# A change to a kernel

A Trainium2 kernel in Tile. Each change is traced through the code before it is run; then its result is given, and at the end why.

## The inputs

The reference program's inputs, by name, type and shape:

~~~text
x: float32 [3125, 256]
src: int32 [103125]
dst: int32 [103125]
edge_attr_16: float32 [103125, 16]
edge_attr_4: float32 [103125, 4]
L0_gnn_Wp: float32 [256, 256]
L0_gnn_a_src: float32 [1, 8, 32]
L0_gnn_a_trg: float32 [1, 8, 32]
L0_gnn_Wskip: float32 [256, 256]
L0_gnn_bias: float32 [256]
L0_mix_Wqkv: float32 [256, 768]
L0_mix_Wproj: float32 [256, 256]
L0_mix_bproj: float32 [256]
L0_mix_ln_g: float32 [256]
L0_mix_ln_b: float32 [256]
L0_mix_Wg1: float32 [256, 64]
L0_mix_bg1: float32 [64]
L0_mix_Wg2: float32 [64, 256]
L0_mix_bg2: float32 [256]
L0_ffn_gamma: float32 [256]
L0_ffn_beta: float32 [256]
L0_ffn_Wr: float32 [256, 8]
L0_ffn_br: float32 [8]
L0_ffn_W1: float32 [8, 256, 512]
L0_ffn_b1: float32 [8, 512]
L0_ffn_W2: float32 [8, 512, 256]
L0_ffn_b2: float32 [8, 256]
L1_gnn_W1: float32 [4, 64, 256]
L1_gnn_a1: float32 [4, 128]
L1_gnn_W2: float32 [256, 256]
L1_gnn_a2: float32 [512]
L1_mix_Wq: float32 [256, 256]
L1_mix_Wk: float32 [256, 256]
L1_mix_Wv: float32 [256, 256]
L1_mix_Wm: float32 [256, 256]
L1_mix_W1: float32 [512, 512]
L1_mix_W2: float32 [512, 256]
L1_mix_g1: float32 [256]
L1_mix_b1: float32 [256]
L1_mix_g2: float32 [256]
L1_mix_b2: float32 [256]
L1_ffn_sW1: float32 [256, 256]
L1_ffn_sb1: float32 [256]
L1_ffn_sW2: float32 [256, 128]
L1_ffn_sb2: float32 [128]
L1_ffn_sW3: float32 [128, 256]
L1_ffn_sb3: float32 [256]
L1_ffn_eW1: float32 [4, 256, 128]
L1_ffn_eb1: float32 [4, 128]
L1_ffn_eW2: float32 [4, 128, 64]
L1_ffn_eb2: float32 [4, 64]
L1_ffn_eW3: float32 [4, 64, 256]
L1_ffn_eb3: float32 [4, 256]
L1_ffn_gW: float32 [256, 4]
L1_ffn_gb: float32 [4]
L2_gnn_W: float32 [256, 256]
L2_gnn_att_src: float32 [4, 64]
L2_gnn_att_dst: float32 [4, 64]
L2_gnn_bias: float32 [256]
L2_gnn_gamma: float32 [256]
L2_gnn_beta: float32 [256]
L2_mix_Wq: float32 [256, 256]
L2_mix_Wkv: float32 [512, 256]
L2_mix_Wproj: float32 [256, 256]
L2_mix_bproj: float32 [256]
L2_ffn_Wr: float32 [256, 8]
L2_ffn_br: float32 [8]
L2_ffn_W1: float32 [8, 256, 256]
L2_ffn_b1: float32 [8, 256]
L2_ffn_g1: float32 [8, 256]
L2_ffn_be1: float32 [8, 256]
L2_ffn_m1: float32 [8, 256]
L2_ffn_v1: float32 [8, 256]
L2_ffn_W2: float32 [8, 256, 256]
L2_ffn_b2: float32 [8, 256]
L2_ffn_g2: float32 [8, 256]
L2_ffn_be2: float32 [8, 256]
L2_ffn_m2: float32 [8, 256]
L2_ffn_v2: float32 [8, 256]
L2_ffn_Wo: float32 [8, 256, 256]
L2_ffn_bo: float32 [8, 256]
L3_gnn_W_n: float32 [256, 256]
L3_gnn_attn_l: float32 [8, 32, 4]
L3_gnn_attn_r: float32 [8, 32, 4]
L3_gnn_attn_m: float32 [8, 16, 4]
L3_mix_kln_weight: float32 [8, 1, 32]
L3_mix_kln_bias: float32 [8, 1, 32]
L3_mix_vln_weight: float32 [8, 1, 32]
L3_mix_vln_bias: float32 [8, 1, 32]
L3_ffn_W1: float32 [256, 1024]
L3_ffn_b1: float32 [1024]
L3_ffn_Wg: float32 [1024, 8]
L3_ffn_bg: float32 [8]
L3_ffn_Wd: float32 [8, 1024, 256]
L3_ffn_bd: float32 [8, 256]
~~~

## The kernel

This version passes the check below. Parts that the changes do not touch are left out, as marked.

~~~python
from contextlib import ExitStack
import numpy as np
import concourse.bacc as bacc
import concourse.bass as bass
import concourse.tile as tile
from concourse import mybir
from concourse.bass_utils import run_bass_kernel_spmd
F32 = mybir.dt.float32
BF16 = mybir.dt.bfloat16
I32 = mybir.dt.int32
U8 = mybir.dt.uint8
AF = mybir.ActivationFunctionType
OP = mybir.AluOpType
AX = mybir.AxisListType
PSUM = bass.MemoryType.PSUM
DRAM = bass.MemoryType.DRAM
P = 128
N = 3125
TP = 125
NT = N // TP
C = 256
KC = C // P
NE = 806
EP = P * NE
CH = 13
NCH = NE // CH
HI = 25
# ... lines 28 to 31 left out
GN = 5
NG = N // GN
SEG = 256
ROW = 32
NR = EP // ROW
KEYS = HI * GN
SC = 8
NQ = 202
MARGIN = 4
GROUPS = [(0, 4), (4, 4), (8, 4), (12, 4), (16, 3), (19, 3), (22, 3)]
def dview(ap, offset, dims):
    return bass.AP(tensor=ap.tensor, offset=ap.offset + offset, ap=[list(d) for d in dims])
class Net:
    def __init__(self, ctx, tc, ins):
# ... lines 46 to 49 left out
        self.dram = ctx.enter_context(tc.tile_pool(name="dram", bufs=1, space=DRAM))
        c = self.const
        d = c.tile([P, P], F32, name="freeminuspart")
        nc.gpsimd.iota(d, pattern=[[1, P]], base=0, channel_multiplier=-1, allow_small_or_imprecise_dtypes=True)
        self.ident = c.tile([P, P], F32, name="ident")
        nc.vector.tensor_scalar(self.ident, d, 0.0, None, op0=OP.is_equal)
        self.below = c.tile([P, P], F32, name="below")
        nc.vector.tensor_scalar(self.below, d, 0.0, None, op0=OP.is_lt)
        self.above = c.tile([P, P], F32, name="above")
        nc.vector.tensor_scalar(self.above, d, 0.0, None, op0=OP.is_gt)
        self.iota = c.tile([P, P], F32, name="iota")
        nc.gpsimd.iota(self.iota, pattern=[[1, P]], base=0, channel_multiplier=0, allow_small_or_imprecise_dtypes=True)
        self.iota_p = c.tile([P, 1], F32, name="iota_p")
        nc.gpsimd.iota(self.iota_p, pattern=[[1, 1]], base=0, channel_multiplier=1, allow_small_or_imprecise_dtypes=True)
        self.ones = c.tile([P, P], F32, name="ones")
# ... lines 65 to 67 left out
    def sort_edges(self):
# ... lines 69 to 71 left out
        with ExitStack() as s:
# ... lines 73 to 83 left out
            lo = c.tile([P, NE], F32, name="lo")
            hi = c.tile([P, NE], F32, name="hi")
# ... lines 86 to 117 left out
            for i, a in enumerate((off, cnt)):
                p_t = ps.tile([HI, P], F32, name="p_em")
# ... lines 120 to 124 left out
            for k in range(NCH):
                cs = slice(k * CH, (k + 1) * CH)
                row = w.tile([P, CH * P], I32, name="row")
# ... lines 128 to 136 left out
                oh_t = w.tile([P, CH, P], F32, name="oh_t")
# ... lines 138 to 140 left out
                p_q = ps.tile([P, CH, HI], F32, name="p_q")
# ... lines 142 to 159 left out
                base = w.tile([P, CH], F32, name="base")
# ... lines 161 to 175 left out
    def graph(self):
# ... lines 177 to 188 left out
        with ExitStack() as s:
# ... lines 190 to 220 left out
            node = w.tile([TP, NT], F32, name="node_n")
# ... lines 222 to 242 left out
    def transposed(self, psum, out, src, scale=None, shift=None):
        nc = self.nc
        for i, (t0, nt) in enumerate(GROUPS):
            for k in range(KC):
                p = psum.tile([P, 4, TP], F32, name="p_tr")
                for t in range(nt):
                    nc.tensor.transpose(p[:, t, :], src[:, t0 + t, k * P:(k + 1) * P], self.ident[:TP, :TP])
                o = out[:, k, t0 * TP:(t0 + nt) * TP]
                q = p[:, :nt, :].rearrange("p t n -> p (t n)")
                if scale is not None:
                    nc.vector.tensor_scalar(o, q, scale[:, k:k + 1], shift[:, k:k + 1], op0=OP.mult, op1=OP.add)
                elif (i + k) % 2:
                    nc.vector.tensor_copy(o, q)
                else:
                    nc.scalar.activation(o, q, AF.Copy)
# ... lines 258 to 276 left out
    def gnn_nodes(self, name, xT, H, EC):
        nc, tc = self.nc, self.tc
        D = C // H
        HW = H * (D + 1)
# ... lines 281 to 309 left out
        with tc.tile_pool(name="zero", bufs=1) as c:
# ... lines 311 to 319 left out
    def gnn_edges(self, name, H, EC, slope, masked=False):
        nc, tc = self.nc, self.tc
        D = C // H
        HW = H * (D + 1)
# ... lines 324 to 329 left out
        with ExitStack() as s:
# ... lines 331 to 334 left out
            nc.gpsimd.indirect_dma_start(out=head, out_offset=None, in_=self.etab,
                                         in_offset=bass.IndirectOffsetOnAxis(ap=self.head_i, axis=0))
            z0 = ex0 = m0 = None
            for k in range(NCH):
                cs = slice(k * CH, (k + 1) * CH)
                z = w.tile([P, CH, W], F32, name="z_edge")
                for j in range(CH):
                    nc.gpsimd.indirect_dma_start(
                        out=z[:, j, :], out_offset=None, in_=self.table,
                        in_offset=bass.IndirectOffsetOnAxis(ap=self.src[:, k * CH + j:k * CH + j + 1], axis=0))
# ... lines 345 to 399 left out
            row = c.tile([P, HW + H], F32, name="carry_row")
# ... lines 401 to 419 left out
    def gnn_gather(self, att, sums, carry, H, eps=None, loop_slope=None):
        nc, tc = self.nc, self.tc
        D = C // H
        HW = H * (D + 1)
        G = 5
        with ExitStack() as s:
# ... lines 426 to 431 left out
            for t0 in range(0, NT, G):
                ts = slice(t0, t0 + G)
                both = [w.tile([TP, G, HW + H], F32, name=f"g{i}") for i in range(2)]
                for t in range(G):
                    for g, rows, at in zip(both, (sums, carry), (self.last_i, self.carry_i)):
                        nc.gpsimd.indirect_dma_start(
                            out=g[:, t, :], out_offset=None, in_=rows,
                            in_offset=bass.IndirectOffsetOnAxis(ap=at[:, t0 + t:t0 + t + 1], axis=0))
# ... lines 440 to 470 left out
            if eps is not None:
# ... lines 472 to 477 left out
                p_t = ps.tile([TP, TP], F32, name="p_gt")
# ... lines 479 to 511 left out
    def row(self, pool, name, parts=TP):
# ... lines 513 to 524 left out
    def layernorm(self, out, src):
        nc = self.nc
        with self.tc.tile_pool(name="ln", bufs=2) as w:
            mv = w.tile([TP, NT, 2], F32, name="mv")
            for t in range(NT):
                st = w.tile([TP, nc.vector.BN_STATS_DIM], F32, name="bn_st", bufs=4)
                nc.vector.bn_stats(st, src[:, t, :])
                nc.vector.bn_aggr(mv[:, t, :], st)
            rstd = w.tile([TP, NT], F32, name="rstd")
            nc.scalar.activation(rstd, mv[:, :, 1], AF.Sqrt, bias=self.eps5[:TP], scale=1.0)
            nc.vector.reciprocal(rstd, rstd)
            for t in range(NT):
                nc.vector.tensor_scalar(out[:, t, :], src[:, t, :], mv[:, t, 0:1], rstd[:, t:t + 1],
                                        op0=OP.subtract, op1=OP.mult)
    def first_max(self, pool, v, tag):
        nc = self.nc
        _, n, E = v.shape
        back = pool.tile([TP, E], F32, name="back")
        nc.vector.tensor_scalar(back, self.iota[:TP, :E], float(E), None, op0=OP.subtract)
        back_b = back[:, None, :].to_broadcast([TP, n, E])
        mx = pool.tile([TP, n], F32, name="mx_" + tag)
        nc.vector.tensor_reduce(mx, v, AX.X, OP.max)
        one = pool.tile([TP, n, E], F32, name="one_" + tag)
        nc.vector.tensor_tensor(one, v, mx[:, :, None].to_broadcast([TP, n, E]), OP.is_equal)
        nc.vector.tensor_mul(one, one, back_b)
        at = pool.tile([TP, n], F32, name="at_" + tag)
        nc.vector.tensor_reduce(at, one, AX.X, OP.min)
        nc.vector.tensor_tensor(one, back_b, at[:, :, None].to_broadcast([TP, n, E]), OP.is_equal)
        return mx, one
    def top2(self, pool, v):
        nc = self.nc
        _, n, E = v.shape
# ... lines 557 to 563 left out
        w1 = pool.tile([TP, n], F32, name="w1")
        nc.vector.tensor_scalar(w1, w2, 1.0, None, op0=OP.add)
# ... lines 566 to 571 left out
    def softmax(self, pool, v):
        nc = self.nc
        _, n, E = v.shape
        mx = pool.tile([TP, n], F32, name="sm_max")
        nc.vector.tensor_reduce(mx, v, AX.X, OP.max)
        p = pool.tile([TP, n, E], F32, name="sm")
        nc.vector.tensor_sub(p, v, mx[:, :, None].to_broadcast([TP, n, E]))
        nc.scalar.activation(p, p, AF.Exp)
        nc.vector.tensor_reduce(mx, p, AX.X, OP.add)
        nc.vector.reciprocal(mx, mx)
        nc.vector.tensor_mul(p, p, mx[:, :, None].to_broadcast([TP, n, E]))
        return p
    def scores(self, pool, psum, xT, n, w, b):
        nc = self.nc
        E = w.shape[-1]
        kn = xT.shape[1]
        p = psum.tile([TP, n, E], F32, name="p_score", bufs=1)
        for t in range(n):
            self.mm(p[:, t, :], [(xT[:, k, t * TP:(t + 1) * TP], w[:, k, :]) for k in range(kn)])
        v = pool.tile([TP, n, E], F32, name="score")
        nc.vector.tensor_add(v, p, b[:, None, :].to_broadcast([TP, n, E]))
        return v
    def add_weighted_biases(self, pool, psum, x, wf, b):
        nc = self.nc
        _, n, E = wf.shape
        for t in range(n):
            p = psum.tile([E, TP], F32, name="p_tr")
            nc.tensor.transpose(p, wf[:, t, :], self.ident[:TP, :TP])
            wt = pool.tile([E, TP], F32, name="wf_t")
            nc.vector.tensor_copy(wt, p)
            q = psum.tile([TP, C], F32, name="p_y")
            nc.tensor.matmul(q, wt, b, start=True, stop=True)
            nc.vector.tensor_add(x[:, t, :], x[:, t, :], q)
    def mm(self, p, pairs):
        for i, (a, b) in enumerate(pairs):
            self.nc.tensor.matmul(p, a, b, start=(i == 0), stop=(i == len(pairs) - 1))
    def elu_plus_1(self, pool, out, p, tag):
        nc = self.nc
        shape = list(out.shape)
# ... lines 611 to 666 left out
                    p = ps.tile([TP, C], F32, name="p_tr")
# ... lines 668 to 690 left out
                    p = ps.tile([P, 512], F32, name="p_tr")
# ... lines 692 to 700 left out
        with self.tc.tile_pool(name="elu", bufs=2) as w:
# ... lines 702 to 705 left out
    def gnn0_out(self, x, xT, att):
        nc, tc = self.nc, self.tc
        with ExitStack() as s:
# ... lines 709 to 711 left out
            bias = self.row(c, "L0_gnn_bias", parts=1)
# ... lines 713 to 717 left out
    def ffn0_weights(self, c):
        nc = self.nc
        E = 8
        w1 = self.experts(c, "L0_ffn_W1", E, C)
        w2 = self.experts(c, "L0_ffn_W2", E, 512)
        b1 = self.vecs(c, "L0_ffn_b1", E, 512)
# ... lines 724 to 729 left out
    def ffn0(self, x, xn, xT, weights):
        nc, tc = self.nc, self.tc
        E, F = 8, 4
        with ExitStack() as s:
# ... lines 734 to 736 left out
            w1, w2, b1, b2, wr, br, g, b = weights
# ... lines 738 to 748 left out
                        p = ps.tile([P, 512], F32, name="p_tr")
# ... lines 750 to 752 left out
                        q = ps.tile([TP, C], F32, name="p_y")
# ... lines 754 to 756 left out
    def linear_attention(self, c, w, ps, ps1, xT, wq, wk, wv, v_scale, finish, out):
# ... lines 758 to 777 left out
        for t0, nt in GROUPS:
            n = nt * TP
            cs = slice(t0 * TP, t0 * TP + n)
            for m in range(KC):
# ... lines 782 to 785 left out
                p_n = ps.tile([P, 512], F32, name="p_num", bufs=1)
# ... lines 787 to 791 left out
    def mix1(self, x, xn, xT):
        nc, tc = self.nc, self.tc
        with ExitStack() as s:
# ... lines 795 to 799 left out
            w1 = self.weight(c, "L1_mix_W1", rows=512)
            w2 = self.weight(c, "L1_mix_W2", rows=512)
            g1, b1 = self.vec(c, "L1_mix_g1"), self.vec(c, "L1_mix_b1")
# ... lines 803 to 826 left out
                    p = ps.tile([TP, C], F32, name="p_tr")
# ... lines 828 to 836 left out
        with self.tc.tile_pool(name="elu", bufs=2) as w:
# ... lines 838 to 840 left out
    def ffn1_weights(self, c):
        nc = self.nc
        E = 4
        s1, s2, s3 = (self.weight(c, f"L1_ffn_sW{i}", rows=r) for i, r in ((1, 256), (2, 256), (3, 128)))
# ... lines 845 to 854 left out
    def ffn1(self, x, xn, xT, weights):
        nc, tc = self.nc, self.tc
        E = 4
        with ExitStack() as s:
# ... lines 859 to 861 left out
            s1, s2, s3, sb1, sb2, sb3, e1, e2, e3, eb1, eb2, eb3, gw, gb = weights
# ... lines 863 to 871 left out
                    p = ps.tile([P, 512], F32, name="p_tr")
# ... lines 873 to 875 left out
                p = ps.tile([P, 512], F32, name="p_tr")
# ... lines 877 to 879 left out
                    q = ps.tile([TP, C], F32, name="p_y")
# ... lines 881 to 883 left out
                    p = ps.tile([P, 512], F32, name="p_tr")
# ... lines 885 to 892 left out
                        q = ps.tile([TP, C], F32, name="p_y")
# ... lines 894 to 896 left out
    def gnn2_out(self, x, xn, att):
        nc, tc = self.nc, self.tc
        with tc.tile_pool(name="g2", bufs=1) as c:
            bias, gamma, beta = (self.row(c, "L2_gnn_" + n) for n in ("bias", "gamma", "beta"))
# ... lines 901 to 926 left out
    def ffn2_weights(self, c):
        nc = self.nc
        E = 8
        w1, w2, wo = (self.experts(c, "L2_ffn_" + n, E, C) for n in ("W1", "W2", "Wo"))
# ... lines 931 to 946 left out
    def ffn2(self, x, xn, xT, weights):
        nc, tc = self.nc, self.tc
        E = 8
        with ExitStack() as s:
# ... lines 951 to 953 left out
            w1, w2, wo, bo, wr, br, norms = weights
# ... lines 955 to 967 left out
                            p = ps.tile([P, 512], F32, name="p_tr")
# ... lines 969 to 972 left out
                        q = ps.tile([TP, C], F32, name="p_y")
# ... lines 974 to 976 left out
    def mix3(self, x, xn, xT):
        nc, tc = self.nc, self.tc
        H, D = 8, 32
# ... lines 980 to 1019 left out
    def ffn3_weights(self, c):
        nc = self.nc
        E, F = 8, 8
        wd = c.tile([P, F, E, C], F32, name="w_d")
        for e in range(E):
            (nc.sync if e % 2 else nc.scalar).dma_start(wd[:, :, e, :], self.ins["L3_ffn_Wd"][e].rearrange("(k p) f -> p k f", p=P))
        w1 = self.weight(c, "L3_ffn_W1")
        b1 = self.vec(c, "L3_ffn_b1", rows=1024)
        wg, bg = self.weight(c, "L3_ffn_Wg", rows=1024), self.row(c, "L3_ffn_bg")
        bd = c.tile([E, C], F32, name="bd")
        nc.sync.dma_start(bd, self.ins["L3_ffn_bd"])
        return wd, w1, b1, wg, bg, bd
    def ffn3(self, x, xn, xT, weights, out):
        nc, tc = self.nc, self.tc
        E, F = 8, 8
        with ExitStack() as s:
            w = s.enter_context(tc.tile_pool(name="f3w", bufs=2))
            ps = s.enter_context(tc.tile_pool(name="f3p", bufs=2, space=PSUM))
            wd, w1, b1, wg, bg, bd = weights
            self.layernorm(xn, x)
            self.transposed(ps, xT, xn)
            for t0, nt in GROUPS:
                n = nt * TP
                cs = slice(t0 * TP, t0 * TP + n)
                h = w.tile([P, F, 512], F32, name="h", bufs=1)
                for f in range(F):
                    p = ps.tile([P, 512], F32, name="p_tr")
                    self.mm(p[:, :n], [(w1[:, k, f * P:(f + 1) * P], xT[:, k, cs]) for k in range(KC)])
                    nc.scalar.activation(h[:, f, :n], p[:, :n], AF.Gelu, bias=b1[:, f:f + 1], scale=1.0)
                prob = self.softmax(w, self.scores(w, ps, h, nt, wg, bg))
                _, one = self.first_max(w, prob, "1")
                nc.vector.tensor_mul(one, one, prob)
                self.add_weighted_biases(w, ps, x[:, t0:t0 + nt, :], one, bd)
                for t in range(nt):
                    for e in range(0, E, 2):
                        q = ps.tile([TP, 2, C], F32, name="p_y")
                        self.mm(q.rearrange("p e f -> p (e f)"),
                                [(h[:, f, t * TP:(t + 1) * TP], wd[:, f, e:e + 2, :].rearrange("p e f -> p (e f)")) for f in range(F)])
                        for i in range(2):
                            nc.vector.scalar_tensor_tensor(x[:, t0 + t, :], q[:, i, :], one[:, t, e + i:e + i + 1],
                                                           x[:, t0 + t, :], op0=OP.mult, op1=OP.add)
                nc.sync.dma_start(out[:, t0:t0 + nt, :], x[:, t0:t0 + nt, :])
    def begin_layer(self, x, xn, xT):
        self.layernorm(xn, x)
        with self.tc.tile_pool(name="xt_p", bufs=2, space=PSUM) as ps:
            self.transposed(ps, xT, xn)
    def attend(self, name, xT, H, EC, slope, masked=False):
        self.gnn_nodes(name, xT, H, EC)
        return self.gnn_edges(name, H, EC, slope, masked)
class Dense(Net):
    def prepare(self, pool, xT):
# ... lines 1071 to 1073 left out
        with ExitStack() as s:
# ... lines 1075 to 1084 left out
            at = w.tile([TP, GN], F32, name="at")
# ... lines 1086 to 1092 left out
            for b in range(GN):
                nc.gpsimd.indirect_dma_start(out=seg[:, b, :], out_offset=None, in_=ins["segments"],
                                             in_offset=bass.IndirectOffsetOnAxis(ap=at_i[:, b:b + 1], axis=0))
            lo = w.tile([TP, GN, SEG], F32, name="seg_lo")
# ... lines 1097 to 1115 left out
            nc.vector.tensor_reduce(size, own, AX.X, OP.add)
            nc.vector.tensor_reduce(found[:TP, 0:1], size, AX.X, OP.add)
            large = w.tile([TP, GN], F32, name="large")
            nc.vector.tensor_scalar(large, size, 254.0, 1e6, op0=OP.is_gt, op1=OP.mult)
            more = w.tile([TP, 1], F32, name="more")
            nc.vector.tensor_reduce(more, large, AX.X, OP.add)
# ... lines 1122 to 1124 left out
            above, under = w.tile([P, NE], F32, name="col_lo"), w.tile([P, NE], F32, name="col_hi")
            for t in range(NT):
                c0, c1 = self.columns(t)
                nc.gpsimd.memset(under[:, c0:], float((t + 1) * TP))
            for t in reversed(range(NT)):
                c0, c1 = self.columns(t)
                nc.gpsimd.memset(above[:, :c1], float(t * TP))
            nc.vector.tensor_tensor(above, dst, above, OP.is_ge)
            nc.vector.tensor_tensor(under, dst, under, OP.is_lt)
            nc.vector.tensor_mul(above, above, under)
            nc.vector.tensor_reduce(found[:, 1:2], above, AX.X, OP.add)
            p_f = ps.tile([1, 2], F32, name="p_f")
            nc.tensor.matmul(p_f, self.ones[:, 0:1], found, start=True, stop=True)
            gw = self.gnn_weight(w, ps, "g0", 8)
            ends = w.tile([16, 2, len(GROUPS)], F32, name="ends")
            for i, (t0, nt) in enumerate(GROUPS):
                p = ps.tile([16, 512], F32, name="p_e")
                self.mm(p[:, :nt * TP], [(gw[:, k, C:], xT[:, k, t0 * TP:(t0 + nt) * TP]) for k in range(KC)])
                nc.vector.tensor_reduce(ends[:, 0, i:i + 1], p[:, :nt * TP], AX.X, OP.max)
                nc.vector.tensor_reduce(ends[:, 1, i:i + 1], p[:, :nt * TP], AX.X, OP.min)
            both = w.tile([16, 2], F32, name="both_ends")
            nc.vector.tensor_reduce(both[:, 0:1], ends[:, 0, :], AX.X, OP.max)
            nc.vector.tensor_reduce(both[:, 1:2], ends[:, 1, :], AX.X, OP.min)
            edge = w.tile([1, 2], F32, name="edge")
            for i, op in enumerate((OP.max, OP.min)):
                p = ps.tile([1, 16], F32, name="p_e")
                nc.tensor.transpose(p, both[:, i:i + 1], self.ident[:16, :16])
# ... lines 1152 to 1154 left out
                nc.vector.tensor_reduce(edge[:, i:i + 1], e[:, :8], AX.X, op)
            ok = w.tile([1, 4], F32, name="ok_f")
            nc.vector.tensor_scalar(ok[:, :2], p_f, float(NED), None, op0=OP.is_equal)
# ... lines 1158 to 1164 left out
    def counts(self):
        nc, tc = self.nc, self.tc
        self.count_d = self.dram.tile([NS, P, N], U8, name="count_d")
        B = 20
        with ExitStack() as s:
            c = s.enter_context(tc.tile_pool(name="cnt", bufs=1))
            w = s.enter_context(tc.tile_pool(name="cntw", bufs=2))
            ps = s.enter_context(tc.tile_pool(name="cntp", bufs=3, space=PSUM))
            by_edge = []
            for i, name in enumerate(("lo_t", "key_t")):
# ... lines 1175 to 1177 left out
                for b in range(GN):
                    p = ps.tile([P, 2, TP], F32, name="p_t")
                    for i in range(2):
                        nc.tensor.transpose(p[:, i, :], x[:, b, i * P:(i + 1) * P], self.ident[:TP, :TP])
                    nc.scalar.activation(t[:, b * TP:(b + 1) * TP, :], p.rearrange("p i g -> p g i"), AF.Copy)
# ... lines 1183 to 1185 left out
            nc.vector.tensor_copy(is_lo, self.iota[:, :, None].to_broadcast([P, P, 2 * B]))
# ... lines 1187 to 1189 left out
            for g0 in range(0, NG, B):
                n = min(B, NG - g0)
                ohs = []
                for x, ref, K, name in ((lo_t, is_lo, P, "oh_lo"), (key_t, is_key, KEYS, "oh_key")):
                    oh = w.tile([P, K, 2 * B], BF16, name=name)
                    v = x[:, g0:g0 + n, :].rearrange("p g i -> p (g i)")
                    nc.vector.tensor_tensor(oh[:, :, :2 * n], v[:, None, :].to_broadcast([P, K, 2 * n]),
                                            ref[:, :, :2 * n], OP.is_equal)
                    ohs.append(oh)
                oh_lo, oh_key = ohs
                at = g0 * GN % 500
                if at == 0:
                    stage = w.tile([P, NS, 500], U8, name="stage")
                for u in range(0, n, 4):
# ... lines 1204 to 1209 left out
                    o = stage[:, :, at + u * GN:at + (u + m) * GN]
                    nc.scalar.activation(o.rearrange("p t (g d) -> p t g d", d=GN),
                                         p[:, :m, :].rearrange("p g (t d) -> p t g d", d=GN), AF.Copy)
                if at + n * GN == 500 or g0 + n == NG:
                    d0, nd = g0 * GN - at, at + n * GN
                    nc.sync.dma_start(self.count_d[:, :, d0:d0 + nd].rearrange("t p d -> p t d"), stage[:, :, :nd])
    def dense_nodes(self, c, name, xT, H, slope):
        nc, tc = self.nc, self.tc
        D = C // H
        HW = H * (D + 1)
        zs = c.tile([P, NS, HW + 31], F32, name="zs")
        bar = c.tile([P, NS, H], F32, name="bar")
        q_d = self.dram.tile([H, N], F32, name="q_" + name)
        with ExitStack() as s:
            w = s.enter_context(tc.tile_pool(name="dn", bufs=1))
            ps = s.enter_context(tc.tile_pool(name="dnp", bufs=2, space=PSUM))
            gw = self.gnn_weight(w, ps, name, H)
            q = w.tile([H, N], F32, name="q")
            for t0, nt in GROUPS:
                cs = slice(t0 * TP, (t0 + nt) * TP)
                p = ps.tile([H, 512], F32, name="p_q")
                self.mm(p[:, :nt * TP], [(gw[:, k, C + H:], xT[:, k, cs]) for k in range(KC)])
                nc.scalar.activation(q[:, cs], p[:, :nt * TP], AF.Exp, scale=1.0 - slope)
# ... lines 1233 to 1237 left out
            for t in range(NS):
                n = min(P, N - t * P)
                p = ps.tile([P, C + H], F32, name="p_z")
                self.mm(p[:n], [(xT[:, k, t * P:t * P + n], gw[:, k, :C + H]) for k in range(KC)])
                zh = zs[:n, t, :HW].rearrange("p (h d) -> p h d", h=H)
                nc.scalar.activation(zh[:, :, :D], p[:n, :C].rearrange("p (h d) -> p h d", h=H), AF.Copy)
                nc.vector.tensor_copy(es[:n, t, :], p[:n, C:])
            nc.scalar.activation(bar, es, AF.Exp, scale=slope - 1.0)
            nc.scalar.activation(es, es, AF.Exp)
            nc.vector.tensor_scalar(es, es, 2.0 ** -30, None, op0=OP.mult)
# ... lines 1248 to 1252 left out
    def weigh(self, w, q, bar, a, n, K, name="pt"):
        pt = w.tile([P, 875], F32, name=name)
        self.nc.vector.scalar_tensor_tensor(pt[:K, :n], q, bar, a[:K, :n], op0=OP.max, op1=OP.mult)
        return pt
    def count_tile(self, w, t, d0, n, loops):
        nc = self.nc
        K = min(P, N - t * P)
        a = w.tile([P, 875], U8, name="a")
        nc.sync.dma_start(a[:K, :n], self.count_d[t, :K, d0:d0 + n])
        if loops:
            lo, hi = max(t * P, d0), min(t * P + K, d0 + n)
            if lo < hi:
                nc.vector.tensor_add(a[:K, lo - d0:hi - d0], a[:K, lo - d0:hi - d0], self.ident[:K, lo - t * P:hi - t * P])
        return a, K
    def dense(self, att, name, xT, H, slope, loops=False):
        nc, tc = self.nc, self.tc
        D = C // H
        W = D + 1
        with ExitStack() as s:
# ... lines 1272 to 1275 left out
            wp = s.enter_context(tc.tile_pool(name="dap", bufs=6))
            wo = s.enter_context(tc.tile_pool(name="dao", bufs=1))
            ps1 = s.enter_context(tc.tile_pool(name="dap1", bufs=1, space=PSUM))
            ps = s.enter_context(tc.tile_pool(name="dapp", bufs=2, space=PSUM))
            for h0 in range(0, H, 4):
                for t0, nt in ((0, 6), (6, 6), (12, 6), (18, 7)):
# ... lines 1282 to 1285 left out
                    nc.scalar.dma_start(q[:, :, :n], dview(q_d, h0 * N + d0, [[0, P], [N, 4], [1, n]]))
                    acc = [ps1.tile([P, 2, 512], F32, name=f"acc{i}") for i in range(2 if H == 8 else 3)]
                    for t in range(NS):
                        a, K = self.count_tile(wa, t, d0, n, loops)
                        pts = [self.weigh(wp, q[:K, i, :n], bar[:K, t, h0 + i:h0 + i + 1], a, n, K) for i in range(4)]
                        st = dict(start=(t == 0), stop=(t == NS - 1))
                        for b, (b0, b1) in enumerate(banks):
                            for i in range(4):
                                z = (h0 + i) * W
                                nc.tensor.matmul(acc[i // 2][64 * (i % 2):64 * (i % 2) + 64, b, :b1 - b0],
                                                 zs[:K, t, z:z + 64], pts[i][:K, b0:b1], **st)
                            if H == 4:
                                for i in range(4):
                                    z = i * W + D
                                    nc.tensor.matmul(acc[2][32 * i:32 * i + 32, b, :b1 - b0],
                                                     zs[:K, t, z:z + 32], pts[i][:K, b0:b1], **st)
                    os = []
                    for i, p in enumerate(acc):
                        o = wo.tile([P, 2, 512], F32, name=f"o{i}")
                        for b, (b0, b1) in enumerate(banks):
                            nc.scalar.activation(o[:, b, :b1 - b0], p[:, b, :b1 - b0], AF.Copy)
                        os.append(o)
                    for t in range(nt):
                        b, at = divmod(t, half)
                        p = ps.tile([TP, len(os), P], F32, name="p_o")
                        for i, o in enumerate(os):
                            nc.tensor.transpose(p[:, i, :], o[:, b, at * TP:(at + 1) * TP], self.ident)
# ... lines 1313 to 1323 left out
    def dense_one(self, x, name, xT, slope):
        nc, tc = self.nc, self.tc
        with ExitStack() as s:
            c = s.enter_context(tc.tile_pool(name="da", bufs=1))
            zs, bar, q_d = self.dense_nodes(c, name, xT, 1, slope)
            q = c.tile([P, N], F32, name="q_all")
            nc.scalar.dma_start(q, dview(q_d, 0, [[0, P], [1, N]]))
            wa = s.enter_context(tc.tile_pool(name="daa", bufs=4))
            wp = s.enter_context(tc.tile_pool(name="dap", bufs=6))
            wo = s.enter_context(tc.tile_pool(name="dao", bufs=4))
            ps = s.enter_context(tc.tile_pool(name="dapp", bufs=2, space=PSUM))
            for t0, nt in GROUPS:
                d0, n = t0 * TP, nt * TP
                acc = [ps.tile([TP, C + 1], F32, name=f"acc{i}") for i in range(nt)]
                for t in range(NS):
                    a, K = self.count_tile(wa, t, d0, n, False)
                    pt = self.weigh(wp, q[:K, d0:d0 + n], bar[:K, t, :], a, n, K)
# ... lines 1341 to 1343 left out
                for i in range(nt):
# ... lines 1345 to 1347 left out
                    nc.vector.scalar_tensor_tensor(x[:, t0 + i, :], acc[i][:, :C], inv, x[:, t0 + i, :],
                                                   op0=OP.mult, op1=OP.add)
    def edge_attention(self, x, xT):
        nc, tc, ins = self.nc, self.tc, self.ins
        H, D, EC = 8, 32, 32
        HW = H * (D + 1)
        W = HW + EC
        table = self.dram.tile([N, W], F32, name="tab3")
        with ExitStack() as s:
            c = s.enter_context(tc.tile_pool(name="ea", bufs=1))
            er = c.tile([TP, NT, EC], F32, name="er")
            src = c.tile([P, NE], I32, name="src_i")
            nc.sync.dma_start(src, ins["src_t"])
            dst_i = c.tile([P, NE], I32, name="dst_i")
# ... lines 1362 to 1366 left out
            node = c.tile([TP, NT], F32, name="node")
            nc.gpsimd.iota(node, pattern=[[TP, NT]], base=0, channel_multiplier=1, allow_small_or_imprecise_dtypes=True)
            with ExitStack() as s2:
                w = s2.enter_context(tc.tile_pool(name="eaw", bufs=1))
                wz = s2.enter_context(tc.tile_pool(name="eaz", bufs=3))
                ps = s2.enter_context(tc.tile_pool(name="eap", bufs=2, space=PSUM))
                gw = self.gnn_weight(w, ps, "g3", EC)
                for t in range(NT):
                    p = ps.tile([TP, C + 2 * EC], F32, name="p_z")
                    self.mm(p, [(xT[:, k, t * TP:(t + 1) * TP], gw[:, k, :]) for k in range(KC)])
                    z = wz.tile([TP, W], F32, name="z_row")
                    zh = z[:, :HW].rearrange("p (h d) -> p h d", h=H)
                    nc.scalar.activation(zh[:, :, :D], p[:, :C].rearrange("p (h d) -> p h d", h=H), AF.Copy)
# ... lines 1380 to 1385 left out
            ps = s.enter_context(tc.tile_pool(name="ep", bufs=2, space=PSUM))
            ps3 = s.enter_context(tc.tile_pool(name="ep3", bufs=3, space=PSUM))
            acc = {}
            cols = [self.columns(t) for t in range(NT)]
            for c0 in range(0, NE, SC):
# ... lines 1391 to 1393 left out
                for j in range(n):
                    nc.gpsimd.indirect_dma_start(
                        out=z[:, j, :], out_offset=None, in_=table,
                        in_offset=bass.IndirectOffsetOnAxis(ap=src[:, c0 + j:c0 + j + 1], axis=0))
                row = w.tile([TP, SC * P], I32, name="row")
                nc.sync.dma_start(row[:, :nq * 512], dview(ins["dst_row"], c0 * P, [[0, TP], [1, nq * 512]]))
# ... lines 1400 to 1407 left out
                for t in here:
                    q0, q1 = quads[t]
                    hot[t] = w.tile([TP, SC * P], F32, name="hot", bufs=4)
                    nc.vector.tensor_scalar(hot[t][:, q0 * 512:q1 * 512], row[:, q0 * 512:q1 * 512], node[:, t:t + 1], None,
                                            op0=OP.is_equal)
                for q in range(nq):
                    o = p_m[32 * q:32 * q + 32, :]
                    qs = slice(q * 512, (q + 1) * 512)
                    mine = [t for t in here if quads[t][0] <= q < quads[t][1]]
                    self.mm(o, [(attn_m, ef[:, qs])] + [(er[:, t, :], hot[t][:, qs]) for t in mine])
                m_sb = w.tile([P, 512], F32, name="m_sb")
                nc.scalar.activation(m_sb[:32 * nq], p_m[:32 * nq], AF.Copy)
                p_e = ps.tile([P, 4, P], F32, name="p_e")
                for j in range(4):
                    nc.tensor.transpose(p_e[:, j, :32 * nq], m_sb[:32 * nq, j * P:(j + 1) * P], self.ident[:32 * nq, :32 * nq])
# ... lines 1423 to 1429 left out
                nc.vector.tensor_reduce(e, l4.rearrange("p c t h -> p c h t"), AX.X, OP.add)
                nc.vector.scalar_tensor_tensor(e, e, 0.2, e, op0=OP.mult, op1=OP.max)
                nc.scalar.activation(e, e, AF.Exp, scale=1.0 / 3.0)
                zh = z[:, :n, :HW].rearrange("p c (h d) -> p c h d", h=H)
                nc.vector.tensor_mul(zh, zh, e[:, :, :, None].to_broadcast([P, n, H, D + 1]))
                for t in here:
                    a, b = max(cols[t][0], c0), min(cols[t][1], c0 + n)
                    oh = w.tile([P, SC, TP], F32, name="oh", bufs=4)
                    nc.vector.scalar_tensor_tensor(oh[:, :b - a, :], self.iota[:, None, :TP].to_broadcast([P, b - a, TP]),
                                                   float(t * TP), dst[:, a:b][:, :, None].to_broadcast([P, b - a, TP]),
                                                   op0=OP.add, op1=OP.is_equal)
                    if a == cols[t][0]:
                        acc[t] = ps3.tile([TP, HW], F32, name="p_acc")
                    for k in range(a, b):
                        nc.tensor.matmul(acc[t], oh[:, k - a, :], z[:, k - c0, :HW], start=(k == cols[t][0]), stop=(k == cols[t][1] - 1))
                    if b == cols[t][1]:
                        v = acc[t].rearrange("p (h d) -> p h d", h=H)
                        inv = w.tile([TP, H], F32, name="inv")
                        nc.vector.tensor_scalar(inv, v[:, :, D], 1e-30, None, op0=OP.max)
                        nc.vector.reciprocal(inv, inv)
# ... lines 1450 to 1455 stand in the diff
        pool = self.ctx.enter_context(tc.tile_pool(name="x", bufs=1))
        x = pool.tile([TP, NT, C], F32, name="x")
        xn = pool.tile([TP, NT, C], F32, name="xn")
        xT = pool.tile([P, KC, N], F32, name="xT")
        nc.sync.dma_start(x, x_in.rearrange("(t p) c -> p t c", p=TP))
        out_v = out.rearrange("(t p) c -> p t c", p=TP)
        self.begin_layer(x, xn, xT)
        ok = nc.values_load(self.prepare(pool, xT)[0:1, 0:1], min_val=0, max_val=1)
        with tc.If(ok > 0) as either:
            self.layers(x, xn, xT, out_v)
        with either.Else():
            self.general(x, xn, xT, out_v)
    def layers(self, x, xn, xT, out):
        nc, tc = self.nc, self.tc
        self.counts()
        self.mix0(x, xn, xT)
        self.dense(xn, "g0", xT, 8, 0.2)
        with tc.tile_pool(name="ffn0", bufs=1) as wp:
            weights = self.ffn0_weights(wp)
            self.gnn0_out(x, xT, xn)
            self.ffn0(x, xn, xT, weights)
        self.begin_layer(x, xn, xT)
        self.mix1(x, xn, xT)
        self.dense(xn, "g1", xT, 4, 0.01)
        self.elu(xn)
        with tc.tile_pool(name="at_p", bufs=2, space=PSUM) as ps:
            self.transposed(ps, xT, xn)
        with tc.tile_pool(name="ffn1", bufs=1) as wp:
            weights = self.ffn1_weights(wp)
            self.dense_one(x, "g1b", xT, 0.01)
            self.ffn1(x, xn, xT, weights)
        self.begin_layer(x, xn, xT)
        self.mix2(x, xT)
        with tc.tile_pool(name="att2", bufs=1) as ap:
            att = ap.tile([TP, NT, C], F32, name="att")
            self.dense(att, "g2", xT, 4, 0.2, loops=True)
            self.gnn2_out(x, xn, att)
        with tc.tile_pool(name="ffn2", bufs=1) as wp:
            self.ffn2(x, xn, xT, self.ffn2_weights(wp))
        self.begin_layer(x, xn, xT)
# ... lines 1496 to 1502 stand in the diff
        self.graph()
        self.make_eterms()
        sums, carry = self.attend("g0", xT, 8, 8, 0.2)
        self.mix0(x, xn, xT)
        with tc.tile_pool(name="ffn0", bufs=1) as wp:
            weights = self.ffn0_weights(wp)
            self.gnn_gather(xn, sums, carry, 8, eps=1e-16)
            self.gnn0_out(x, xT, xn)
            self.ffn0(x, xn, xT, weights)
        self.begin_layer(x, xn, xT)
        sums, carry = self.attend("g1", xT, 4, 4, 0.01)
        self.mix1(x, xn, xT)
        self.gnn_gather(xn, sums, carry, 4)
        self.elu(xn)
        with tc.tile_pool(name="at_p", bufs=2, space=PSUM) as ps:
            self.transposed(ps, xT, xn)
        sums, carry = self.attend("g1b", xT, 1, 1, 0.01)
        with tc.tile_pool(name="ffn1", bufs=1) as wp:
            weights = self.ffn1_weights(wp)
            self.gnn_gather(xn, sums, carry, 1)
            nc.vector.tensor_add(x, x, xn)
            self.ffn1(x, xn, xT, weights)
# ... lines 1525 to 1527 left out
        with tc.tile_pool(name="ffn2", bufs=1) as wp:
            weights = self.ffn2_weights(wp)
# ... lines 1530 to 1533 left out
            self.ffn2(x, xn, xT, weights)
# ... lines 1535 to 1537 left out
        with tc.tile_pool(name="ffn3", bufs=1) as wp:
            weights = self.ffn3_weights(wp)
            self.gnn_gather(xn, sums, carry, 8)
            nc.vector.tensor_add(x, x, xn)
            self.ffn3(x, xn, xT, weights, out)
def head_blocks(a):
    H, D, T = a.shape
    o = np.zeros((H, D, T, H), a.dtype)
    for h in range(H):
        o[h, :, :, h] = a[h]
    return o.reshape(H * D, T * H)
def padded(a, value):
    o = np.full((EP,) + a.shape[1:], value, a.dtype)
    o[:a.shape[0]] = a
    return o
def layouts(inputs):
# ... lines 1554 to 1556 left out
    dst, src = padded(inp["dst"], N), padded(inp["src"], 0)
    o["dst_t"], o["src_t"] = dst.reshape(NE, P).T, src.reshape(NE, P).T
    o["dst_row"] = np.concatenate([dst, np.full(NQ * 4 * P - EP, N, dst.dtype)])[None]
    o["row_dst"] = dst[None, ::ROW]
    longer = [np.concatenate([a, np.full(SEG, v, a.dtype)]) for a, v in ((dst, N), (src, 0))]
    at = np.arange(NR)[:, None] * ROW + np.arange(SEG)[None]
    o["segments"] = np.concatenate([a[at] for a in longer], 1)
    e16 = np.zeros((16, NQ * 4 * P), inp["edge_attr_16"].dtype)
    e16[:, :NED] = inp["edge_attr_16"].T
# ... lines 1566 to 1568 left out
    def gnn(name, w, a_src, a_dst):
        o[name + "_w"], o[name + "_wt"], o[name + "_a"] = w, w.T, np.concatenate([a_src, a_dst], 1)
    gnn("g0", inp["L0_gnn_Wp"].T, head_blocks(inp["L0_gnn_a_src"][0][:, :, None]),
# ... lines 1572 to 1575 left out
    gnn("g1b", inp["L1_gnn_W2"].T, a[:C, None], a[C:, None])
# ... lines 1577 to 1580 left out
    o["L0_gnn_Wskip"] = inp["L0_gnn_Wskip"].T
    for k in ("L2_mix_Wq", "L2_mix_Wkv", "L2_mix_Wproj"):
        o[k] = o[k].T
# ... lines 1584 to 1586 left out
def kernel(**inputs):
    arrays = layouts(inputs)
    nc = bacc.Bacc("TRN2", target_bir_lowering=False, num_devices=1)
    ins = {k: nc.dram_tensor("in_" + k, v.shape, mybir.dt.from_np(v.dtype), kind="ExternalInput").ap()
           for k, v in arrays.items()}
    out = nc.dram_tensor("out", (N, C), F32, kind="ExternalOutput").ap()
    with tile.TileContext(nc) as tc:
        with ExitStack() as ctx:
# ... lines 1595 to 1597 left out
~~~

## The check

Each version is built for the chip and then run in the instruction-level simulator with its race detector on. The run must end, and the outputs must be finite and agree with the reference within bounds. A version can fail by a data race, a semaphore race, a deadlock, NaN or inf, wrong values, a read of memory that it has not written, or a refusal by the build. The simulator fills memory that was never written with NaN and refuses most reads of bytes that still belong to an earlier tile. Tile gives a tile its slot at its first write; tiles of one tag take their slots in the order in which the code first writes them, while other ready work may be reordered; a deadlock over slots is found when the kernel is built.

## Change 1, to the kernel above

~~~diff
--- before.py
+++ after.py
@@ -1450,6 +1450,141 @@
                         o = w.tile([TP, H, D], F32, name="o")
                         nc.vector.tensor_mul(o, v[:, :, :D], inv[:, :, None].to_broadcast([TP, H, D]))
                         nc.vector.tensor_add(x[:, t, :], x[:, t, :], o.rearrange("p h d -> p (h d)"))
+    def route(self, c, one, nj):
+        nc, tc = self.nc, self.tc
+        _, T, E = one.shape
+        place = c.tile([TP, T], I32, name="place")
+        node = c.tile([P, nj], I32, name="node_of")
+        mats = c.tile([1, nj], I32, name="mats")
+        with ExitStack() as s:
+            w = s.enter_context(tc.tile_pool(name="rt", bufs=1))
+            ps = s.enter_context(tc.tile_pool(name="rtp", bufs=1, space=PSUM))
+            flat = one.rearrange("p t e -> p (t e)")
+            p = ps.tile([TP, 2, 512], F32, name="p_rank")
+            nc.tensor.matmul(p[:, 0, :T * E], self.above[:TP, :TP], flat, start=True, stop=True)
+            nc.tensor.matmul(p[:, 1, :T * E], self.ones[:TP, :TP], flat, start=True, stop=True)
+            tot = w.tile([TP, T, E], F32, name="tot")
+            nc.vector.tensor_copy(tot, p[:, 1, :T * E].rearrange("p (t e) -> p t e", e=E))
+            at = w.tile([TP, T, E], F32, name="at_e")
+            for e in range(E):
+                nc.vector.tensor_tensor_scan(at[:, :, e], self.ones[:TP, :T], tot[:, :, e], 0.0, OP.mult, OP.add)
+            full = w.tile([TP, E, NT], F32, name="full")
+            steps = w.tile([TP, NT], F32, name="steps")
+            nc.vector.tensor_scalar(steps, self.iota[:TP, :NT], float(P), None, op0=OP.mult)
+            nc.vector.tensor_tensor(full, at[:, T - 1, :][:, :, None].to_broadcast([TP, E, NT]),
+                                    steps[:, None, :].to_broadcast([TP, E, NT]), OP.is_gt)
+            tiles = w.tile([TP, E], F32, name="tiles_e")
+            nc.vector.tensor_reduce(tiles, full, AX.X, OP.add)
+            end = w.tile([TP, E], F32, name="end_e")
+            nc.vector.tensor_tensor_scan(end, self.ones[:TP, :E], tiles, 0.0, OP.mult, OP.add)
+            start = w.tile([TP, E], F32, name="start_e")
+            nc.vector.tensor_sub(start, end, tiles)
+            nc.vector.tensor_scalar(start, start, float(P), None, op0=OP.mult)
+            nc.vector.tensor_sub(at, at, tot)
+            nc.vector.tensor_add(at, at, p[:, 0, :T * E].rearrange("p (t e) -> p t e", e=E))
+            nc.vector.tensor_add(at, at, start[:, None, :].to_broadcast([TP, T, E]))
+            nc.vector.tensor_mul(at, at, one)
+            nc.vector.tensor_reduce(place, at, AX.X, OP.add)
+            over = w.tile([1, nj, E], F32, name="over")
+            nc.vector.tensor_tensor(over, self.iota[0:1, :nj][:, :, None].to_broadcast([1, nj, E]),
+                                    end[0:1, None, :].to_broadcast([1, nj, E]), OP.is_ge)
+            e = w.tile([1, nj], F32, name="e_j")
+            nc.vector.tensor_reduce(e, over, AX.X, OP.add)
+            nc.vector.tensor_scalar(mats, e, float(E - 1), float(C), op0=OP.min, op1=OP.mult)
+            lo_i = w.tile([TP, T], I32, name="lo_i")
+            nc.vector.tensor_scalar(lo_i, place, 127, None, op0=OP.bitwise_and)
+            lo = w.tile([TP, T], F32, name="lo_f")
+            nc.vector.tensor_copy(lo, lo_i)
+            nc.vector.tensor_scalar(lo_i, place, 7, None, op0=OP.logical_shift_right)
+            hi = w.tile([TP, T], F32, name="hi_f")
+            nc.vector.tensor_copy(hi, lo_i)
+            n = w.tile([TP, NT], F32, name="node_n")
+            nc.gpsimd.iota(n, pattern=[[TP, NT]], base=0, channel_multiplier=1, allow_small_or_imprecise_dtypes=True)
+            p_n = ps.tile([P, nj], F32, name="p_n")
+            for t0 in range(0, T, NT):
+                a = w.tile([TP, NT, P], F32, name="oh_p")
+                nc.vector.tensor_tensor(a, lo[:, t0:t0 + NT][:, :, None].to_broadcast([TP, NT, P]),
+                                        self.iota[:TP, None, :].to_broadcast([TP, NT, P]), OP.is_equal)
+                b = w.tile([TP, NT, nj], F32, name="oh_t")
+                nc.vector.tensor_tensor(b, hi[:, t0:t0 + NT][:, :, None].to_broadcast([TP, NT, nj]),
+                                        self.iota[:TP, None, :nj].to_broadcast([TP, NT, nj]), OP.is_equal)
+                nc.vector.tensor_mul(b, b, n[:, :, None].to_broadcast([TP, NT, nj]))
+                for t in range(NT):
+                    nc.tensor.matmul(p_n, a[:, t, :], b[:, t, :], start=(t0 + t == 0), stop=(t0 + t == T - 1))
+            nc.vector.tensor_copy(node, p_n)
+        return place, node, mats
+    def routed3(self, x, xn, xT, weights, out):
+        nc, tc = self.nc, self.tc
+        E, F, HID = 8, 8, 1024
+        NJ = (N + E * (P - 1)) // P
+        hid_d = self.dram.tile([N, HID], F32, name="hid_d")
+        y_d = self.dram.tile([NJ * P, C], F32, name="y_d")
+        with ExitStack() as s:
+            c = s.enter_context(tc.tile_pool(name="r3", bufs=1))
+            wd, w1, b1, wg, bg, bd = weights
+            self.layernorm(xn, x)
+            ones = c.tile([TP, NT, E], F32, name="one_e")
+            share = c.tile([TP, NT], F32, name="share")
+            with ExitStack() as s2:
+                w = s2.enter_context(tc.tile_pool(name="r3w", bufs=2))
+                ps = s2.enter_context(tc.tile_pool(name="r3p", bufs=2, space=PSUM))
+                self.transposed(ps, xT, xn)
+                for t0, nt in GROUPS:
+                    n = nt * TP
+                    cs = slice(t0 * TP, t0 * TP + n)
+                    h = w.tile([P, F, 512], F32, name="h", bufs=1)
+                    for f in range(F):
+                        p = ps.tile([P, 512], F32, name="p_tr")
+                        self.mm(p[:, :n], [(w1[:, k, f * P:(f + 1) * P], xT[:, k, cs]) for k in range(KC)])
+                        nc.scalar.activation(h[:, f, :n], p[:, :n], AF.Gelu, bias=b1[:, f:f + 1], scale=1.0)
+                    prob = self.softmax(w, self.scores(w, ps, h, nt, wg, bg))
+                    _, one = self.first_max(w, prob, "1")
+                    nc.vector.tensor_copy(ones[:, t0:t0 + nt, :], one)
+                    nc.vector.tensor_mul(one, one, prob)
+                    nc.vector.tensor_reduce(share[:, t0:t0 + nt], one, AX.X, OP.add)
+                    self.add_weighted_biases(w, ps, x[:, t0:t0 + nt, :], one, bd)
+                    for t in range(nt):
+                        row = w.tile([TP, 2, 512], F32, name="hid_row", bufs=3)
+                        for i in range(2):
+                            p = ps.tile([TP, 512], F32, name="p_y")
+                            for f in range(4):
+                                nc.tensor.transpose(p[:, f * P:(f + 1) * P], h[:, 4 * i + f, t * TP:(t + 1) * TP], self.ident)
+                            if i:
+                                nc.vector.tensor_copy(row[:, i, :], p)
+                            else:
+                                nc.scalar.activation(row[:, i, :], p, AF.Copy)
+                        nc.sync.dma_start(hid_d[(t0 + t) * TP:(t0 + t + 1) * TP, :], row.rearrange("p i f -> p (i f)"))
+            place, node, mats = self.route(c, ones, NJ)
+            wd2 = wd.rearrange("p k e f -> p k (e f)")
+            with ExitStack() as s2:
+                w = s2.enter_context(tc.tile_pool(name="r3x", bufs=3))
+                ps = s2.enter_context(tc.tile_pool(name="r3q", bufs=2, space=PSUM))
+                for j in range(NJ):
+                    mat = nc.values_load(mats[0:1, j:j + 1], engines=(mybir.EngineType.PE,), min_val=0, max_val=(E - 1) * C)
+                    hr = w.tile([P, HID], F32, name="hid_tile")
+                    nc.gpsimd.indirect_dma_start(out=hr, out_offset=None, in_=hid_d,
+                                                 in_offset=bass.IndirectOffsetOnAxis(ap=node[:, j:j + 1], axis=0))
+                    ht = w.tile([P, F, P], F32, name="hid_t", bufs=2)
+                    for i in range(2):
+                        p = ps.tile([P, 4, P], F32, name="p_t")
+                        for f in range(4):
+                            nc.tensor.transpose(p[:, f, :], hr[:, (4 * i + f) * P:(4 * i + f + 1) * P], self.ident)
+                        if i:
+                            nc.vector.tensor_copy(ht[:, 4:, :], p)
+                        else:
+                            nc.scalar.activation(ht[:, :4, :], p, AF.Copy)
+                    q = ps.tile([P, C], F32, name="p_q")
+                    self.mm(q, [(ht[:, f, :], wd2[:, f, bass.ds(mat, C)]) for f in range(F)])
+                    y = w.tile([P, C], F32, name="y_tile")
+                    nc.scalar.activation(y, q, AF.Copy)
+                    nc.sync.dma_start(y_d[j * P:(j + 1) * P, :], y)
+                for t in range(NT):
+                    y = w.tile([TP, C], F32, name="y_own", bufs=4)
+                    nc.gpsimd.indirect_dma_start(out=y, out_offset=None, in_=y_d,
+                                                 in_offset=bass.IndirectOffsetOnAxis(ap=place[:, t:t + 1], axis=0))
+                    nc.vector.scalar_tensor_tensor(x[:, t, :], y, share[:, t:t + 1], x[:, t, :], op0=OP.mult, op1=OP.add)
+                    if t % 5 == 4:
+                        nc.sync.dma_start(out[:, t - 4:t + 1, :], x[:, t - 4:t + 1, :])
     def run(self, x_in, out):
         nc, tc = self.nc, self.tc
         self.setup_dense()
@@ -1496,7 +1631,7 @@
         self.mix3(x, xn, xT)
         self.edge_attention(x, xT)
         with tc.tile_pool(name="ffn3", bufs=1) as wp:
-            self.ffn3(x, xn, xT, self.ffn3_weights(wp), out)
+            self.routed3(x, xn, xT, self.ffn3_weights(wp), out)
     def general(self, x, xn, xT, out):
         nc, tc = self.nc, self.tc
         self.sort_edges()
~~~

### Trace

1. Hunks in order.
- Hunk 1a adds `route`: const tiles `place` [125,25] I32, `node` [128,32] I32 and `mats` [1,32] I32; pool "rt" (bufs 1); PSUM pool "rtp" with `p_rank` (2 banks) and `p_n` (1 bank).
- Hunk 1b adds `routed3`: DRAM tiles `hid_d` [3125,1024] and `y_d` [NJ*128,256]; pools "r3", "r3w", "r3p", "r3x", "r3q"; a PE register offset `mat`; indirect gathers.
- Hunk 2 makes `layers` call `self.routed3` instead of `self.ffn3`. The `general` branch keeps `ffn3`.

2. Tile count. NJ = (3125 + 8*127)//128 = 4141//128 = 32. Each expert takes ceil(c/128) tiles, at most (c+127)/128, so the sum is at most 4141/128, and being an integer it is at most 32. Slots run 0 to 4095, and `y_d` has 4096 rows.

3. Ranks. `self.above` is `is_gt` on free minus partition, so above[k,m] = 1 for m > k. The first matmul gives, at partition m, the sum over k < m: an exclusive rank within column t. The all-ones matmul gives column totals. T*E = 200 columns, and each output sits in its own 512-float bank of `p_rank`. Each is a single start/stop matmul.

4. Scan over t. `tensor_tensor_scan(at[:, :, e], ones, tot[:, :, e], 0.0, OP.mult, OP.add)` makes state = 1*state + tot, an inclusive prefix. `full` reads `at[:, T - 1, :]`, the expert's count, before `tensor_sub(at, at, tot)` rewrites it; both are DVE instructions that Tile orders by tile access. At t=0 the later value is 0 + rank; at t=24 it is the sum of the first 24 totals + rank. Does `full` stop too early? Steps are 0,128,...,3072; a count of 3125 exceeds all 25 and gives 25 = ceil(3125/128). A count of 0 gives 0, and 128 gives 1. Correct at the edges.

5. Start and place. `end` is the inclusive sum of tiles; `start` = (end - tiles)*128. Multiplying by the one-hot `one` and reducing over E leaves a single slot. Values are under 4096, exact in fp32. `flat` stays one-hot because `ones` is copied before `tensor_mul(one, one, prob)`. `tensor_tensor` with `p[:, 0, ...]` has one PSUM input, which is allowed.

6. `nc.vector.tensor_reduce(place, at, AX.X, OP.add)` writes int32 from fp32 input. Could a builder check for low-precision accumulation refuse it? The output is a 4-byte type and the engine computes in fp32 internally; seven of eight addends are zero. The Trainium skill does not say how the builder classes int32 here. No printed line proves acceptance, so this remains a risk.

7. Tile to expert. `over` counts experts with j >= end[e]. With end = (3,5,...), j=2 gives 0, j=3 gives 1, j=5 gives at least 2, skipping empty experts. For unused j the count is 8, clipped to 7; times 256 gives 1792. `mats` lies in 0..1792, matching `max_val=(E - 1) * C`.

8. Inverse map. `place` & 127 and `place` >> 7 are integer operations on int32, with int32 output and fp32 copies after. For T = 25 the `t0` loop runs once. Matmul t adds a[node,lo]*b[node,hi]*id into `p_n[lo,hi]`; start at t=0 and stop at t=24. Each slot receives at most one non-zero id, at most 3124. Unused slots accumulate zero, so `node` is fully written and never out of range. `p_n` is one 128-byte row in its own bank.

9. Hidden rows. `h[:, 4*i+f, t*TP:(t+1)*TP]` is [128,125]; its transpose with the 128x128 identity is [125,128], placed in `p[:, f*P:(f+1)*P]`. Four of them fill 2048 bytes, one bank. Row column i*512 + f*128 + p is hidden unit (4i+f)*128+p. GROUPS cover 0..24, so all 3125 rows of `hid_d` are written. Are bytes unwritten in `row`? Both i=0 (scalar) and i=1 (vector) halves are full.

10. PSUM in "r3p": `p_tr` x2, `p_score` x1, `p_y` x2 = 5 banks. "r3q": `p_t` x2 and `p_q` x2 = 4. "rtp": 3. The pools close in turn, so none exceeds 8.

11. SBUF. x, xn, xT take 76200; ffn3 weights take 65536+8192+1024+about 320 = about 75072. "r3" is about 1300. "r3w" holds h 16384, rows 12288 and small tiles near 2000. That is about 183000 against about 212992. Unseen constants remain, and visible ones are about 3 KiB. "r3x" is 12288+8192+3072+4096 = 27648, similar. "rt" is near 20 KB. It fits unless unseen constants exceed about 26 KB.

12. Can the `hid_d` gather overtake the row stores? A DMA reading what another wrote must wait on its completion, as the Trainium skill's DMA page states. `hid_d` is a Tile DRAM tile and `in_=hid_d` names it whole, so Tile adds the waits. The index comes from `node`, itself a tile. The same tracking closes `y_d`: trips j=0, 15 and 31 store rows 0.., 1920.. and 3968..4095; gathers begin after them, and no row stays NaN.

13. Expert product. `ht[:, :4]` and `ht[:, 4:]` cover all 8 chunks. `wd2[:, f, bass.ds(mat, C)]` has row length 2048; 1792+256 = 2048 is the last legal end. wd is [P,k,e,f], so offset e*256 chooses expert e. The dynamic step is within the free dimension and both operands start at partition 0. `values_load(..., engines=(PE,))` gives the register to the engine that uses it. Do 32 loads exhaust registers? Each value serves only its eight matmuls; the library allocates registers. How early the scheduler may hoist loads is not shown.

14. Slots. `hid_tile` 3, `hid_t` 2, `y_tile` 3 are first written in code order and released after reads in the same trip. `y_own` is a separate tag, so gathers waiting for all `y_d` stores cannot hold a slot those stores need. `h` with one buffer waits for the previous group's transposes, which need only `p_y` and `row`. No cycle appears.

15. Final sum. `share` is the selected probability; x += y*share, with the bias added earlier via `one`*prob. This equals the old sum, as the unselected terms were zero. Output stores fire at t=4,9,14,19,24 and cover all 25 columns.

16. Forecast: no certain fault was found. The riskiest new access is the `y_d` gather, closed by `self.dram.tile([NJ * P, C], ...)` with all 32 stores on that tracked tile. The residual doubt is a builder refusal over the int32 reduce or PE registers. A pass is expected.

Verdict before the run: it passes the check (chance of passing: 72 in 100).

### Result

The version was refused by the build.

~~~text
ValueError: Not accumulating in float32! This might be a precision bug. Fix or silence `with nc.allow_low_precision(reason=...):`
  line 1600, in run: self.layers(x, xn, xT, out_v)
  line 1634, in layers: self.routed3(x, xn, xT, self.ffn3_weights(wp), out)
  line 1557, in routed3: place, node, mats = self.route(c, ones, NJ)
  line 1487, in route: nc.vector.tensor_reduce(place, at, AX.X, OP.add)
~~~

## Trying a fix

Step 6 found this fault: the message's line 1487 is its `tensor_reduce(place, at, AX.X, OP.add)`, and `place` is I32. A repair can sum into float32 and convert separately. The other reduces with `OP.add` in `route` and `routed3` already write F32 tiles.

~~~diff
--- before.py
+++ after.py
@@ -1485,5 +1485,7 @@
             nc.vector.tensor_add(at, at, start[:, None, :].to_broadcast([TP, T, E]))
             nc.vector.tensor_mul(at, at, one)
-            nc.vector.tensor_reduce(place, at, AX.X, OP.add)
+            place_f = w.tile([TP, T], F32, name="place_f")
+            nc.vector.tensor_reduce(place_f, at, AX.X, OP.add)
+            nc.vector.tensor_copy(place, place_f)
             over = w.tile([1, nj, E], F32, name="over")
             nc.vector.tensor_tensor(over, self.iota[0:1, :nj][:, :, None].to_broadcast([1, nj, E]),
~~~

The sum now lands in a float32 tile, and the copy converts whole numbers below 4096 without loss. The new tile adds 128 bytes per partition to pool "rt", far below the space left. The refusal may have hidden a later one: the 32 loads into PE registers, the register offset in `wd2`, or the integer operations on `place`. Those are the main doubt; the slot arithmetic looks sound. Chance of passing: 77 in 100.

The patched version passed the check.

The run confirms that the build accepts the version and that its outputs agree with the reference in the simulator; it was not run on a chip. The patch cures the refusal and takes back nothing of the change: it adds one copy and one small tile. The register loads and integer operations that the forecast doubted passed too. The printed code shows no other additive reduce into an integer tile.

## Why change 1 failed

The rule behind the message is that a `tensor_reduce` with `OP.add` must end in float32 unless low precision is explicitly allowed. It goes by the type of the output, not by the values. Seven of the eight products along E are zero and each place is at most 4095, far below the 2^24 up to which the Vector engine's fp32 arithmetic is exact for integers, so no wrong number was at stake.

Nothing had protected this line before: change 1 brought it in. A conversion by `tensor_copy` accumulates nothing, so the rule does not reach it.

On a chip. The build refuses this version, so no program exists and nothing reaches a chip.

The trace in hindsight. Step 6 reached the exact line and asked the right question, then left it as "a risk", and step 16 forecast a pass. It leaned on the zero addends and on "a 4-byte type", neither of which makes the output float32. The code's own pattern was a warning: `tiles`, `e` and `share` are reduced with `OP.add` into F32 tiles, and the other integer tiles of `route` are written by `tensor_copy` or `tensor_scalar`. `place` alone broke it.

Step 16 set PE registers beside the reduce as a doubt. The patched version keeps all 32 `values_load` calls unchanged and passes, so that doubt was empty. The arithmetic on counts and slots in steps 2 to 5 holds.

To carry over. When a change adds a `tensor_reduce` with `OP.add`, look up the dtype of its output tile: by the message, anything but float32 is refused unless low precision is allowed, even when the sum is exact and the output is 4 bytes wide.
